# A change to a kernel

A Trainium2 kernel in raw Bass. Each change is traced through the code before it is run; then its result is given, and at the end why.

## The inputs

From the reference program:

~~~python
kernel_name = 'mk_decoder_postln_d1_seqx_r8_446aa3'
~~~

The reference program's inputs, by name, type and shape:

~~~text
x: float32 [8, 256, 128]
ctx_1024: float32 [8, 512, 128]
mask_BxS2_bk0: bool [8, 512]
L0_attn_q_proj_weight: float32 [128, 128]
L0_attn_k_proj_weight: float32 [128, 128]
L0_attn_v_proj_weight: float32 [128, 128]
L0_attn_o_proj_weight: float32 [128, 128]
L0_xattn_g1: float32 [128]
L0_xattn_b1: float32 [128]
L0_xattn_g2: float32 [128]
L0_xattn_b2: float32 [128]
L0_xattn_Wq: float32 [128, 1024]
L0_xattn_Wkv: float32 [128, 2048]
L0_xattn_Wout: float32 [1024, 128]
L0_ffn_w_router: float32 [128, 8]
L0_ffn_w1: float32 [8, 128, 256]
L0_ffn_w3: float32 [8, 128, 256]
L0_ffn_w2: float32 [8, 256, 128]
L0_ffn_sw1: float32 [128, 256]
L0_ffn_sw3: float32 [128, 256]
L0_ffn_sw2: float32 [256, 128]
~~~

## The kernel

This version passes the check below. Parts that the changes do not touch are left out, as marked.

~~~python
from contextlib import ExitStack
from functools import partial
import concourse.bass as bass
from concourse import mybir
ALU = mybir.AluOpType
ACT = mybir.ActivationFunctionType
AX = mybir.AxisListType
F32 = mybir.dt.float32
F32R = mybir.dt.float32r
U8 = mybir.dt.uint8
U32 = mybir.dt.uint32
P = 128
BANK = 512
SLOTS = 3
O_BANK = 2 * SLOTS
BIG = 1e30
EPS = 1e-5
class Shared:
    pass
class Order:
    def __init__(self, batches, units, starts):
        self.batches = batches
        due = []
        for kind, (count, first) in starts.items():
            for i in range(count):
                at = first + i * units / count
                due.append((at % units, kind, int(-(at // units)), i))
        due.sort(key=lambda d: d[0])
        self.steps = [d[1:] for d in due]
        assert all(-1 <= rel <= 1 for _, rel, _ in self.steps)
    def window(self, w):
        return [s for s in self.steps if 0 <= w + s[1] < self.batches]
    def run(self, engine, emit, unroll):
        def one(w, value):
            for kind, rel, i in self.window(w):
                emit(kind, value + rel, (w + rel) % 2, i)
        one(-1, -1)
        one(0, 0)
        with engine.Fori(0, (self.batches - 2) // unroll) as turn:
            for n in range(unroll):
                one(1 + n, turn * unroll + 1 + n)
        one(self.batches - 1, self.batches - 1)
        one(self.batches, self.batches)
class Turns:
    def __init__(self, order, kinds, places):
        self.batches, self.places = order.batches, places
        self.mine = [s for s in order.steps if s[0] in kinds]
        assert len(self.mine) % places == 0
        self.at = {(kind, i): n for n, (kind, _, i) in enumerate(self.mine)}
    def place(self, kind, i):
        return self.at[kind, i] % self.places
    def before(self, kind, batch, i):
        while True:
            n = self.at[kind, i]
            rel = self.mine[n][1]
            kind, rel2, i = self.mine[n - self.places]
            batch = batch + (rel2 - rel - (n < self.places))
            if not isinstance(batch, int) or 0 <= batch < self.batches:
                return kind, batch, i
            if batch < -2:
                return None
def hold(dve, place):
    dve.memset(place, 0.0)
def wait(engine, semaphore, count):
    if not isinstance(count, int) or count > 0:
        engine.wait_ge(semaphore, count)
def decoder_layer(nc, x, ctx, mask, wq, wk, wv, wo, g1, b1, g2, b2, xwq, xwkv, xwout,
                  w_router, w1, w3, w2, sw1, sw3, sw2, out):
    B, S, D = x.shape
    C = ctx.shape[1]
    T = S // P
    CT = C // P
    KT = CT + T
    KEYS = C + S
    SH = 16
    SD = D // SH
    SG = 4
    XH = 16
    XD = xwq.shape[1] // XH
    PAIRS = XH // 2
    INNER = XH * XD
    E, _, HID = w1.shape
    HB = HID // P
    NE = E + 1
    assert D == P and XD == 64 and SD == 8 and S == 2 * P and HB == 2
    top = ExitStack()
    def sem(name):
        return top.enter_context(nc.semaphore(name))
    def sb(stack, name, shape, dt=F32):
        return stack.enter_context(nc.sbuf_tensor(name, shape, dt))
    with top:
        ps = top.enter_context(nc.psum_tensor("ps", [P, 8, BANK], F32))
        def slot(s, n=2 * BANK, at=0):
            return ps[:, 2 * s:2 * s + 2, :].rearrange("p a b -> p (a b)")[:, at:at + n]
        ident = sb(top, "ident", [P, P])
        ones = sb(top, "ones", [P, S])
        state = sb(top, "state", [P, B * T, D])
        stats = sb(top, "stats", [P, B * KT, 6])
        mean = sb(top, "mean", [P, B * KT])
        rstd = sb(top, "rstd", [P, B * KT])
        var = sb(top, "var", [P, B * KT])
        tmp = sb(top, "tmp", [P, B * KT])
        gb = sb(top, "gb", [P, 4])
        w_rt = sb(top, "w_rt", [P, E])
        w_up = sb(top, "w_up", [P, 2, NE, HID])
        w_down = sb(top, "w_down", [P, NE, HB, D])
        cross = ExitStack()
        top.enter_context(cross)
        ctx_all = sb(cross, "ctx_all", [P, B * CT, D])
        keep_all = sb(cross, "keep_all", [P, B, C // 4], U32)
        wk_hi = sb(cross, "wk_hi", [P, INNER], F32R)
        wk_lo = sb(cross, "wk_lo", [P, INNER], F32R)
        wv_hi = sb(cross, "wv_hi", [P, INNER], F32R)
        wv_lo = sb(cross, "wv_lo", [P, INNER], F32R)
        wq_hi = sb(cross, "wq_hi", [P, INNER], F32R)
        wq_lo = sb(cross, "wq_lo", [P, INNER], F32R)
        wout = sb(cross, "wout", [P, PAIRS, D])
        m = Shared()
        m.x, m.ctx, m.mask, m.wq, m.wk, m.wv = x, ctx, mask, wq, wk, wv
        m.wo, m.g1, m.b1, m.g2, m.b2, m.xwq = wo, g1, b1, g2, b2, xwq
        m.xwkv, m.xwout, m.w_router, m.w1, m.w3, m.w2 = xwkv, xwout, w_router, w1, w3, w2
        m.sw1, m.sw3, m.sw2, m.B, m.S, m.D = sw1, sw3, sw2, B, S, D
        m.T, m.C, m.CT, m.KT, m.KEYS, m.SH = T, C, CT, KT, KEYS, SH
        m.SD, m.SG, m.XH, m.XD, m.PAIRS, m.INNER = SD, SG, XH, XD, PAIRS, INNER
        m.E, m.NE, m.HID, m.HB, m.ident, m.ones = E, NE, HID, HB, ident, ones
        m.state, m.stats, m.mean, m.rstd, m.gb, m.w_rt = state, stats, mean, rstd, gb, w_rt
        m.ctx_all, m.keep_all, m.wk_hi, m.wk_lo, m.wv_hi, m.wv_lo = ctx_all, keep_all, wk_hi, wk_lo, wv_hi, wv_lo
        m.wq_hi, m.wq_lo, m.wout, m.w_up, m.w_down = wq_hi, wq_lo, wout, w_up, w_down
        m.loaded_up, m.loaded_down = sem("loaded_up"), sem("loaded_down")
        self_attention(nc, sem, sb, ps, m)
        normalize(nc, sem, "n1", B * T, state, stats, mean, rstd, var, tmp, T, CT, KT, whole=True, again=True)
        cross_attention(nc, sem, sb, ps, slot, m)
        normalize(nc, sem, "n2", B * T, state, stats, mean, rstd, var, tmp, T, CT, KT)
        cross.close()
        experts(nc, sem, sb, ps, slot, m)
        normalize(nc, sem, "n3", B * T, state, stats, mean, rstd, var, tmp, T, CT, KT, out=out)
def normalize(nc, sem, name, tiles, state, stats, mean, rstd, var, tmp, T, CT, KT,
              whole=False, again=False, out=None):
    chain = sem(name + "_chain")
    var_ready = sem(name + "_var_ready")
    std_ready = sem(name + "_std_ready")
    bias_ready = sem(name + "_bias_ready")
    act_tiles = sem(name + "_act_tiles")
    stored = sem(name + "_stored")
    rows = stats[:, :, :].rearrange("p (b k) s -> p b k s", k=KT)
    def per_tile(a, everything):
        v = a[:, :].rearrange("p (b k) -> p b k", k=KT)
        return v if everything else v[:, :, CT:KT]
    rounds = [whole] + [False] * again
    with nc.Block() as block:
        @block.vector
        def _(dve):
            count = [0]
            def link(instruction):
                count[0] += 1
                instruction.then_inc(chain, 1)
                dve.wait_ge(chain, count[0])
            def moments(everything):
                st = rows if everything else rows[:, :, CT:KT, :]
                me, ve, mo, vo = (st[:, :, :, i] for i in (1, 2, 4, 5))
                m, v, t = (per_tile(a, everything) for a in (mean, var, tmp))
                link(dve.tensor_tensor(t, me, mo, ALU.subtract))
                link(dve.tensor_tensor(t, t, t, ALU.mult))
                link(dve.tensor_tensor(v, ve, vo, ALU.add))
                link(dve.tensor_scalar(v, v, 1.0 / P, EPS, ALU.mult, ALU.add))
                link(dve.tensor_scalar(t, t, 0.25, None, ALU.mult))
                link(dve.tensor_tensor(m, me, mo, ALU.add))
                link(dve.tensor_scalar(m, m, 0.5, None, ALU.mult))
                dve.tensor_tensor(v, v, t, ALU.add).then_inc(var_ready, 1)
            def reciprocal_root(n, everything):
                v, t, r = (per_tile(a, everything) for a in (var, tmp, rstd))
                dve.wait_ge(std_ready, n)
                link(dve.reciprocal(r, r))
                link(dve.tensor_tensor(t, r, r, ALU.mult))
                link(dve.tensor_tensor(t, t, v, ALU.mult))
                link(dve.tensor_scalar(t, t, -0.5, 1.5, ALU.mult, ALU.add))
                link(dve.tensor_tensor(r, r, t, ALU.mult))
            def at(i):
                return (i // T) * KT + CT + i % T
            for n, everything in enumerate(rounds):
                moments(everything)
                reciprocal_root(n + 1, everything)
                if n == 0:
# ... lines 184 to 186 left out
                    for i in range(0, tiles, 2):
                        last = dve.tensor_scalar(state[:, i, :], state[:, i, :], mean[:, at(i):at(i) + 1],
                                                 rstd[:, at(i):at(i) + 1], ALU.subtract, ALU.mult)
                        if out is not None or i == tiles - 2:
                            last.then_inc(chain, 1)
                            count[0] += 1
                    dve.wait_ge(chain, count[0])
                    if again:
                        for i in range(0, tiles, 2):
# ... lines 196 to 201 left out
        def _(act):
            for n, everything in enumerate(rounds):
                act.wait_ge(var_ready, n + 1)
                nc.scalar.activation(per_tile(rstd, everything), per_tile(var, everything),
                                     ACT.Sqrt).then_inc(std_ready, 1)
                if n == 0:
                    act.wait_ge(bias_ready, 1)
                    for i in range(1, tiles, 2):
                        at = (i // T) * KT + CT + i % T
                        nc.scalar.activation(state[:, i, :], state[:, i, :], ACT.Identity, scale=rstd[:, at:at + 1],
                                             bias=tmp[:, at:at + 1]).then_inc(act_tiles, 1)
        if out is not None:
            @block.sync
            def _(sp):
                rows_out = out.rearrange("b (j p) d -> p (b j) d", p=P)
                step = 2 * T
                for i in range(0, tiles, step):
                    sp.wait_ge(chain, 12 + (i + step) // 2)
                    sp.wait_ge(act_tiles, (i + step) // 2)
                    sp.dma_start(rows_out[:, i:i + step, :], state[:, i:i + step, :]).then_inc(stored, 16)
                sp.wait_ge(stored, 16 * (tiles // step))
def self_attention(nc, sem, sb, ps, m):
    B, S, D, T, C, CT, KT = m.B, m.S, m.D, m.T, m.C, m.CT, m.KT
    SH, SD, SG, INNER = m.SH, m.SD, m.SG, m.INNER
    ident, state, stats, gb = m.ident, m.state, m.stats, m.gb
    ctx_all, keep_all, wout, w_rt = m.ctx_all, m.keep_all, m.wout, m.w_rt
    SCALE = float(SD) ** -0.5
    HG = SH // SG
    PV_COLS = 3 * P
    RING = 8
    MASKED = 4
    BANKS = 6
    def bank(s, n=BANK, at=0):
        return ps[:, s, at:at + n]
# ... lines 236 to 274 left out
    cross_lo = sem("a_cross_lo")
    full = {k: sem(f"a_{k}_full") for k in ("T", "K", "Q", "V", "S", "PT", "R", "OUT")}
    xh_done, x_ready = sem("a_xh_done"), sem("a_x_ready")
    kh_done, k_ready = sem("a_kh_done"), sem("a_k_ready")
# ... lines 279 to 291 left out
    def taken(kind, batch, i):
        if kind == "PT":
            return (pt_dve if i % 2 else pt_act), batch * (SH // 2) + i // 2 + 1
        semaphore, per, steps = {
            "T": (x_ready, 1, 1), "K": (k_ready, SG, 1), "Q": (q_ready, SG, 1), "V": (v_ready, T, 1),
            "S": (masked_ready, SH * T, T), "R": (rsum_t_ready, SG, 1), "OUT": (added, 1, 1)}[kind]
        return semaphore, batch * per + (i + 1) * steps
    pe_order = Order(B, SH, {
        "S": (SH, -0.5), "PT": (SH, 4.75), "K": (SG, -3.5), "Q": (SG, -4), "V": (T, -4),
        "T": (1, -5), "R": (SG, 9.75), "PV": (SG, 9.5), "OUT": (1, 24)})
    dve_order = Order(B, SH, {
        "S": (SH, -0.5), "K": (SG, -3.5), "Q": (SG, -4.25), "PT": (SH // 2, 5.5),
        "XLO": (1, -5.25), "RECIP": (SG, 5.75), "NORM": (SG, 10), "OUT": (1, 23.5),
        "STATS": (1, 28), "V": (T, -4.5)})
    act_order = Order(B, SH, {
        "EXP": (SH, 3), "PT": (SH // 2, 6.75), "K": (SG, -1.75), "Q": (SG, -3), "R": (SG, 11.25),
        "T": (1, -3.5)})
    pool_order = Order(B, SH, {
        "Q_HEAD": (SH, 1.25), "WIDE": (SG, 10.75)})
    banks = Turns(pe_order, full, BANKS)
    x_rows = m.x.rearrange("b (j p) d -> b p j d", p=P)
    with nc.Block() as block:
        @block.sync
        def _(sp):
            for i, w in enumerate((m.wq, m.wk, m.wv, m.wo)):
                sp.dma_start(raw[:, i, :], w).then_inc(loaded_w, 16)
            def load(kind, b, par, i):
                wait(sp, added, b - 1)
                wait(sp, loaded_x, 16 * b)
                sp.dma_start(x_in[:, par, :, :], x_rows[b]).then_inc(loaded_x, 16)
            Order(B, SH, {"LOAD": (1, -SH)}).run(sp, load, 2)
            for n, (shared, routed) in enumerate(((m.sw1, m.w1), (m.sw3, m.w3))):
                sp.dma_start(m.w_up[:, n, 0, :], shared).then_inc(m.loaded_up, 16)
# ... lines 325 to 330 left out
        def _(pool):
# ... lines 332 to 335 left out
            pool.affine_select(out=ident[:, :], in_=ident[:, :], compare_op=ALU.not_equal, fill=1.0,
                               base=0, pattern=[[-1, P]], channel_multiplier=1).then_inc(consts, 1)
            pool.affine_select(out=causal[:, P:S], in_=causal[:, P:S], compare_op=ALU.is_ge, fill=BIG,
                               base=0, pattern=[[-1, P]], channel_multiplier=1).then_inc(consts, 1)
            dst = ((m.wk_lo[:, :], raw_kv[:, 0:INNER], m.wk_hi[:, :]),
                   (m.wv_lo[:, :], raw_kv[:, INNER:2 * INNER], m.wv_hi[:, :]),
# ... lines 342 to 345 left out
            def emit(kind, b, par, i):
                if kind == "Q_HEAD":
# ... lines 348 to 350 left out
                    pool.tensor_tensor(q_head[:, i % 4, :], q_parts[:, g % 2, :].bitcast(F32),
                                       head_of[:, i % HG:i % HG + 1].broadcast_to([P, S]),
                                       ALU.mult).then_inc(q_head_ready, 1)
                if kind == "WIDE":
                    n = b * SG + i
                    wait(pool, full["R"], n - 1)
                    pool.wait_ge(rsum_ready, n + 1)
                    src = rsum[:, i % 2, :, :].rearrange("p t h -> p (t h)").unsqueeze(2)
                    pool.tensor_tensor(rsum_wide[:, i % 2, :, :, :].rearrange("p t h c -> p (t h) c"),
                                       m.ones[:, :].rearrange("p (a c) -> p a c", c=32),
                                       src.broadcast_to([P, T * HG, 32]), ALU.mult).then_inc(wide_ready, 1)
            pool_order.run(pool, emit, 2)
        @block.scalar
        def _(act):
# ... lines 365 to 377 left out
            def emit(kind, b, par, i):
# ... lines 379 to 381 left out
                if kind in ("K", "Q"):
# ... lines 383 to 385 left out
                    nc.scalar.activation(round_kq[:, "KQ".index(kind), :], bank(banks.place(kind, i), S),
                                         ACT.Copy).then_inc(done, 1)
                if kind == "EXP":
                    n, g = b * SH + i, i // HG
                    wait(act, full["PT"], n - 3)
                    if i % HG == 0:
                        wait(act, rsum_ready, b * SG + g - 1)
                    for j, (lo, hi) in enumerate(((0, P), (P, PV_COLS))):
                        act.wait_ge(masked_ready, T * n + j + 1)
                        r = i % MASKED
                        nc.scalar.activation(probs[:, i % 4, lo:hi], masked[:, r, lo:hi], ACT.Exp,
                                             scale=-1.0, bias=low[:, r, j:j + 1],
                                             accum_out=sums[:, g % 2, j, i % HG:i % HG + 1]).then_inc(exp_done, 1)
                if kind == "PT":
                    g, h = 2 * i // HG, 2 * i
                    act.wait_ge(full["PT"], b * SH + h + 1)
                    wait(act, pv_done, b * SG + g - 1)
                    nc.scalar.activation(probs_t[:, h % RING, :], bank(banks.place("PT", h), PV_COLS),
                                         ACT.Copy).then_inc(pt_act, 1)
                if kind == "R":
                    act.wait_ge(full["R"], b * SG + i + 1)
                    wait(act, heads_ready, b * SG + i - 1)
                    nc.scalar.activation(rsum_t[:, i % 2, :], bank(banks.place("R", i), S), ACT.Copy).then_inc(rsum_t_ready, 1)
            act_order.run(act, emit, 2)
        @block.vector
        def _(dve):
            count = [0]
            def link(instruction):
                count[0] += 1
                instruction.then_inc(setup, 1)
                dve.wait_ge(setup, count[0])
            dve.memset(vals[:, :, :, :, :], 0.0)
            dve.memset(wo_pad[:, :, :], 0.0)
# ... lines 419 to 440 left out
            def emit(kind, b, par, i):
# ... lines 442 to 462 left out
                if kind == "S":
# ... lines 464 to 468 left out
                    for j, (lo, hi) in enumerate(((0, P), (P, PV_COLS))):
                        dve.tensor_tensor_reduce(masked[:, r, lo:hi], bank(s, hi - lo, j * S),
                                                 causal[:, S - (hi - lo):S], 1.0, 3e38, ALU.add, ALU.min,
                                                 low[:, r, j:j + 1]).then_inc(masked_ready, 1)
                if kind == "PT":
                    g, h = 2 * i // HG, 2 * i + 1
                    dve.wait_ge(full["PT"], b * SH + h + 1)
                    wait(dve, pv_done, b * SG + g - 1)
                    dve.tensor_copy(probs_t[:, h % RING, :], bank(banks.place("PT", h), PV_COLS)).then_inc(pt_dve, 1)
                if kind == "RECIP":
                    n = b * SG + i
                    dve.wait_ge(exp_done, T * HG * (n + 1))
                    wait(dve, wide_ready, n - 1)
                    dve.reciprocal(rsum[:, i % 2, :, :], sums[:, i % 2, :, :]).then_inc(rsum_ready, 1)
                if kind == "NORM":
                    n = b * SG + i
                    dve.wait_ge(rsum_t_ready, n + 1)
                    dve.wait_ge(pv_done, n + 1)
                    if i == 0:
                        wait(dve, full["OUT"], b)
                    dve.tensor_tensor(heads_t[:, i, :], ps[:, O_BANK + i % 2, 0:S], rsum_t[:, i % 2, :],
                                      ALU.mult).then_inc(heads_ready, 1)
                if kind == "OUT":
                    dve.wait_ge(full["OUT"], b + 1)
                    dve.tensor_tensor(state[:, bass.ds(b * T, T), :],
                                      bank(banks.place("OUT", 0), T * D).rearrange("p (t d) -> p t d", t=T),
                                      x_in[:, par, :, :], ALU.add).then_inc(added, 1)
                if kind == "STATS":
# ... lines 497 to 501 left out
                    last.then_inc(measured, 1)
            dve_order.run(dve, emit, 2)
        @block.tensor
        def _(pe):
# ... lines 506 to 515 left out
            def emit(kind, b, par, i):
                if kind in full:
                    s = banks.place(kind, i)
                    earlier = banks.before(kind, b, i)
                    if earlier:
                        wait(pe, *taken(*earlier))
                if kind == "T":
                    pe.wait_ge(loaded_x, 16 * (b + 1))
                    for j in range(T):
                        last = nc.tensor.transpose(bank(s, P, j * P), x_in[:, par, j, :], ident[:, :])
                    last.then_inc(full["T"], 1)
                if kind in ("K", "Q", "V"):
                    pe.wait_ge(weights, 1)
                    pe.wait_ge(x_ready, b + 1)
                if kind in ("K", "Q"):
                    wh, wl = (a[:, i, :, :].rearrange("p r c -> p (r c)")
                              for a in ((ak_hi, ak_lo) if kind == "K" else (aq_hi, aq_lo)))
                    nc.tensor.matmul(bank(s, S), wh, xt_hi[:, par, :], start=True, stop=False)
                    nc.tensor.matmul(bank(s, S), wh, xt_lo[:, par, :], start=False, stop=False)
                    nc.tensor.matmul(bank(s, S), wl, xt_hi[:, par, :], start=False, stop=True).then_inc(full[kind], 1)
                if kind == "V":
                    wh, wl = wt_hi[:, 2, :], wt_lo[:, 2, :]
                    xh, xl = (a[:, par, i * P:(i + 1) * P] for a in (xt_hi, xt_lo))
                    nc.tensor.matmul(bank(s, D), xh, wh, start=True, stop=False)
                    nc.tensor.matmul(bank(s, D), xh, wl, start=False, stop=False)
                    nc.tensor.matmul(bank(s, D), xl, wh, start=False, stop=True).then_inc(full["V"], 1)
                if kind == "S":
                    pe.wait_ge(k_ready, b * SG + i // HG + 1)
                    pe.wait_ge(q_head_ready, b * SH + i + 1)
                    for j in range(T):
                        last = nc.tensor.matmul(bank(s, S, j * S), q_head[:, i % 4, j * P:(j + 1) * P],
                                                k_parts[:, i // HG, :], start=True, stop=True)
                    last.then_inc(full["S"], 1)
                if kind == "PT":
                    pe.wait_ge(exp_done, T * (b * SH + i + 1))
                    for j in range(3):
                        last = nc.tensor.transpose(bank(s, P, j * P), probs[:, i % 4, j * P:(j + 1) * P], ident[:, :])
                    last.then_inc(full["PT"], 1)
                if kind == "PV":
                    n = b * SG + i
                    pe.wait_ge(pt_act, (n + 1) * HG // 2)
                    pe.wait_ge(pt_dve, (n + 1) * HG // 2)
                    pe.wait_ge(v_ready, T * (b + 1))
                    wait(pe, heads_ready, n - 1)
                    for kt, lo in ((0, 0), (1, P)):
                        for j in range(HG):
                            h = i * HG + j
                            last = nc.tensor.matmul(ps[32 * j:32 * j + 32, O_BANK + i % 2, lo:S],
                                                    vals[:, par, kt, h, :],
                                                    probs_t[:, h % RING, kt * S:kt * S + S - lo],
                                                    start=(kt == 0), stop=(kt == 1), skip_group_check=True)
                    last.then_inc(pv_done, 1)
                if kind == "R":
                    pe.wait_ge(wide_ready, b * SG + i + 1)
                    for j in range(T):
                        last = nc.tensor.transpose(bank(s, P, j * P),
                                                   rsum_wide[:, i % 2, j, :, :].rearrange("p h c -> p (h c)"), ident[:, :])
                    last.then_inc(full["R"], 1)
                if kind == "OUT":
                    pe.wait_ge(weights, 2)
                    pe.wait_ge(heads_ready, SG * (b + 1))
                    for j in range(T):
                        for g in range(SG):
                            last = nc.tensor.matmul(bank(s, D, j * D), heads_t[:, g, j * P:(j + 1) * P], wo_t[:, g, :],
                                                    start=(g == 0), stop=(g == SG - 1))
                    last.then_inc(full["OUT"], 1)
            pe_order.run(pe, emit, 2)
    mem.close()
def cross_attention(nc, sem, sb, ps, slot, m):
    B, S, D, T, C, CT, KT, KEYS = m.B, m.S, m.D, m.T, m.C, m.CT, m.KT, m.KEYS
    XH, XD, PAIRS = m.XH, m.XD, m.PAIRS
    ident, state, stats, mean, rstd, gb = m.ident, m.state, m.stats, m.mean, m.rstd, m.gb
    UNITS = XH * T
    Q_SCALE = -float(XD) ** -0.5
    mem = ExitStack()
    bar = sb(mem, "bar", [P, 2, KEYS])
    normed = sb(mem, "normed", [P, KT, D])
    y = sb(mem, "y", [P, KEYS])
    k_raw = sb(mem, "k_raw", [P, KEYS])
    y_hi = sb(mem, "y_hi", [P, 2, KEYS], F32R)
    y_lo = sb(mem, "y_lo", [P, 2, KEYS], F32R)
    vals = sb(mem, "xvals", [P, 2, KT, 4 * XD])
    k_parts = sb(mem, "xk_parts", [P, 2, 2, KEYS], F32R)
    q_parts = sb(mem, "xq_parts", [P, 2, 2, S], F32R)
    masked = sb(mem, "xmasked", [P, 4, KEYS])
    spare = sb(mem, "xspare", [P, 4])
    low = sb(mem, "xlow", [P, 4])
    probs = sb(mem, "xprobs", [P, 4, KEYS])
    sums = sb(mem, "xsums", [P, 4, 2, T])
    rsum = sb(mem, "xrsum", [P, 2, 2, T])
    rsum_wide = sb(mem, "xrsum_wide", [P, 2, T, 2, XD])
    rsum_t = sb(mem, "xrsum_t", [P, 2, S])
    probs_t = sb(mem, "xprobs_t", [P, 4, KT, T, P])
    heads_t = sb(mem, "xheads_t", [P, PAIRS, S])
    bar_zeroed = sem("x_bar_zeroed")
    bar_ready = sem("x_bar_ready")
    normed_ready = sem("x_normed_ready")
    full = {k: sem(f"x_{k}_full") for k in ("TC", "TX", "K", "Q", "V", "S0", "S1", "PT", "R", "OUT")}
    yc_ready, yx_ready = sem("x_yc_ready"), sem("x_yx_ready")
    yh_done, y_split = sem("x_yh_done"), sem("x_y_split")
    k_out = sem("x_k_out")
    kh_done, k_ready = sem("x_kh_done"), sem("x_k_ready")
    qh_done, q_ready = sem("x_qh_done"), sem("x_q_ready")
    v_ready = sem("x_v_ready")
    masked_ready = sem("x_masked_ready")
    exp_done = sem("x_exp_done")
    pt_act, pt_dve = sem("x_pt_act"), sem("x_pt_dve")
    rsum_ready = sem("x_rsum_ready")
    wide_ready = sem("x_wide_ready")
    rsum_t_ready = sem("x_rsum_t_ready")
    pv_done = sem("x_pv_done")
    heads_ready = sem("x_heads_ready")
    added = sem("x_added")
    measured = sem("x_measured")
    def taken(kind, batch, i):
        if kind == "PT":
            return (pt_dve if i % 2 else pt_act), batch * (UNITS // 2) + i // 2 + 1
        if kind in ("S0", "S1"):
            return masked_ready, batch * UNITS + 2 * i + "01".index(kind[1]) + 1
        semaphore, per = {
            "TC": (yc_ready, 1), "TX": (yx_ready, 1), "K": (k_out, PAIRS), "Q": (q_ready, PAIRS),
            "V": (v_ready, PAIRS), "R": (rsum_t_ready, PAIRS), "OUT": (added, 1)}[kind]
        return semaphore, batch * per + i + 1
    pe_order = Order(B, UNITS, {
        "S0": (UNITS // 2, -2.25), "S1": (UNITS // 2, -2.25), "K": (PAIRS, -5.75), "Q": (PAIRS, -7.25), "V": (PAIRS, -4),
        "R": (PAIRS, 5.25), "PV": (PAIRS, 5), "PT": (UNITS, 0.75), "OUT": (1, 37.75),
        "TC": (1, -23), "TX": (1, -26)})
    dve_order = Order(B, UNITS, {
        "S": (UNITS, -1.75), "Q": (PAIRS, -6), "HI": (PAIRS, -4.25), "RECIP": (PAIRS, 2.5),
        "NORM": (PAIRS, 9.25), "PT": (UNITS // 2, 2.25), "OUT": (1, 38.5), "NORMED": (1, -26.75),
        "BAR": (1, -26), "Y": (1, -19)})
    act_order = Order(B, UNITS, {
        "K": (PAIRS, -5), "Q": (PAIRS, -6.75), "V": (PAIRS, -3.25), "R": (PAIRS, 5.5),
        "PT": (UNITS // 2, 1.25), "EXP": (UNITS, -1), "TC": (1, -22.75), "TX": (1, -26)})
    pool_order = Order(B, UNITS, {
        "LO": (PAIRS, -17.5), "WIDE": (PAIRS, -9.25), "Y": (1, -25)})
    NARROW = ("Q", "R", "TX", "OUT")
    wide = Turns(pe_order, [k for k in full if k not in NARROW], SLOTS)
    narrow = Turns(pe_order, NARROW, 1)
    NARROW_BANK, HEADS_BANK = O_BANK, O_BANK + 1
    def narrow_bank(n, at=0):
        return ps[:, NARROW_BANK, at:at + n]
    with nc.Block() as block:
        @block.gpsimd
        def _(pool):
            turns = Turns(pool_order, ("LO", "Y", "WIDE"), 1)
            def finished(kind, batch, i):
                semaphore, per = {"LO": (k_ready, PAIRS), "Y": (y_split, 1), "WIDE": (wide_ready, PAIRS)}[kind]
                return semaphore, batch * per + i + 1
            def emit(kind, b, par, i):
                earlier = turns.before(kind, b, i)
                if earlier:
                    wait(pool, *finished(*earlier))
                if kind == "LO":
                    pool.wait_ge(kh_done, b * PAIRS + i + 1)
                    pool.tensor_tensor(k_parts[:, i % 2, 1, :], k_raw[:, :],
                                       k_parts[:, i % 2, 0, :].bitcast(F32), ALU.subtract).then_inc(k_ready, 1)
                if kind == "Y":
                    pool.wait_ge(yh_done, b + 1)
                    pool.tensor_tensor(y_lo[:, par, :], y[:, :], y_hi[:, par, :].bitcast(F32),
                                       ALU.subtract).then_inc(y_split, 1)
                if kind == "WIDE":
                    n = b * PAIRS + i
                    pool.wait_ge(rsum_ready, n + 1)
                    wait(pool, full["R"], n - 1)
                    for j in range(T):
                        last = pool.tensor_tensor(rsum_wide[:, i % 2, j, :, :],
                                                  m.ones[:, 0:P].rearrange("p (a c) -> p a c", c=XD),
                                                  rsum[:, i % 2, :, j:j + 1].broadcast_to([P, 2, XD]), ALU.mult)
                    last.then_inc(wide_ready, 1)
            pool_order.run(pool, emit, 2)
        @block.scalar
        def _(act):
            def emit(kind, b, par, i):
                if kind in ("TC", "TX"):
                    act.wait_ge(full[kind], b + 1)
                    wait(act, y_split, b)
                    lo, hi, g, ready = {"TC": (0, C, 0, yc_ready), "TX": (C, KEYS, 2, yx_ready)}[kind]
                    nc.scalar.activation(y[:, lo:hi], (narrow_bank(hi - lo) if kind == "TX" else slot(wide.place(kind, 0), hi - lo)), ACT.Identity,
                                         scale=gb[:, g:g + 1], bias=gb[:, g + 1:g + 2]).then_inc(ready, 1)
                if kind == "K":
                    act.wait_ge(full["K"], b * PAIRS + i + 1)
                    wait(act, k_ready, b * PAIRS + i)
                    nc.scalar.activation(k_raw[:, :], slot(wide.place("K", i), KEYS), ACT.Copy).then_inc(k_out, 1)
                if kind == "Q":
                    act.wait_ge(full["Q"], b * PAIRS + i + 1)
                    wait(act, full["S1"], b * XH + 2 * (i - 1))
                    nc.scalar.activation(q_parts[:, i % 2, 0, :], narrow_bank(S),
                                         ACT.Copy, scale=Q_SCALE).then_inc(qh_done, 1)
                if kind == "V":
                    act.wait_ge(full["V"], b * PAIRS + i + 1)
                    wait(act, pv_done, b * PAIRS + i // 2 * 2 - 2)
                    half = slice(i % 2 * (KT // 2), (i % 2 + 1) * (KT // 2))
                    nc.scalar.activation(vals[:, i // 2 % 2, half, :].rearrange("p k c -> p (k c)"),
                                         slot(wide.place("V", i), KT // 2 * 4 * XD), ACT.Copy).then_inc(v_ready, 1)
                if kind == "EXP":
                    pair, n = i // 4, b * UNITS + i
                    wait(act, full["PT"], n - 3)
                    if i % 4 == 0:
                        wait(act, rsum_ready, b * PAIRS + pair - 3)
                    act.wait_ge(masked_ready, n + 1)
                    nc.scalar.activation(probs[:, i % 4, :], masked[:, i % 4, :], ACT.Exp, scale=-1.0,
                                         bias=low[:, i % 4:i % 4 + 1],
                                         accum_out=sums[:, pair % 4, i % 2, i // 2 % 2:i // 2 % 2 + 1]).then_inc(exp_done, 1)
                if kind == "PT":
                    act.wait_ge(full["PT"], b * UNITS + 2 * i + 1)
                    wait(act, pv_done, b * PAIRS + i // 2 - 1)
                    nc.scalar.activation(probs_t[:, 2 * (i // 2 % 2), :, i % 2, :],
                                         slot(wide.place("PT", 2 * i), KEYS).rearrange("p (k t) -> p k t", k=KT),
                                         ACT.Copy).then_inc(pt_act, 1)
                if kind == "R":
                    act.wait_ge(full["R"], b * PAIRS + i + 1)
                    wait(act, heads_ready, b * PAIRS + i - 1)
                    nc.scalar.activation(rsum_t[:, i % 2, :], narrow_bank(S), ACT.Copy).then_inc(rsum_t_ready, 1)
            act_order.run(act, emit, 2)
        @block.vector
        def _(dve):
            dve.memset(bar[:, :, C:KEYS], 0.0).then_inc(bar_zeroed, 1)
            def emit(kind, b, par, i):
                if kind == "NORMED":
                    wait(dve, full["TX"], b)
                    wait(dve, full["TC"], b)
                    for j in range(KT):
                        src = (m.ctx_all[:, bass.ds(b * CT + j, 1), :] if j < CT
                               else state[:, bass.ds(b * T + j - CT, 1), :])
                        last = dve.tensor_scalar(normed[:, j:j + 1, :], src, mean[:, bass.ds(b * KT + j, 1)],
                                                 rstd[:, bass.ds(b * KT + j, 1)], ALU.subtract, ALU.mult)
                    last.then_inc(normed_ready, 1)
                if kind == "BAR":
                    wait(dve, masked_ready, (b - 1) * UNITS)
                    dve.tensor_scalar(bar[:, par:par + 1, 0:C], m.keep_all[:, bass.ds(b, 1), :].bitcast(U8), -BIG, BIG,
                                      ALU.mult, ALU.add).then_inc(bar_ready, 1)
                if kind == "Y":
                    dve.wait_ge(yc_ready, b + 1)
                    dve.wait_ge(yx_ready, b + 1)
                    dve.tensor_copy(y_hi[:, par, :], y[:, :]).then_inc(yh_done, 1)
                if kind == "HI":
                    dve.wait_ge(k_out, b * PAIRS + i + 1)
                    wait(dve, full["S1"], b * XH + 2 * (i - 1))
                    dve.tensor_copy(k_parts[:, i % 2, 0, :], k_raw[:, :]).then_inc(kh_done, 1)
                if kind == "Q":
                    dve.wait_ge(qh_done, b * PAIRS + i + 1)
                    dve.scalar_tensor_tensor(out=q_parts[:, i % 2, 1, :], in0=narrow_bank(S),
                                             scalar=Q_SCALE, in1=q_parts[:, i % 2, 0, :].bitcast(F32),
                                             op0=ALU.mult, op1=ALU.subtract).then_inc(q_ready, 1)
                if kind == "S":
                    n = b * UNITS + i
                    dve.wait_ge(bar_zeroed, 1)
                    if i == 0:
                        dve.wait_ge(bar_ready, b + 1)
                    dve.wait_ge(full["S1"], b * XH + i // 2 + 1)
                    wait(dve, exp_done, n - 3)
                    hold(dve, spare[:, i % 4:i % 4 + 1])
                    dve.tensor_tensor_reduce(masked[:, i % 4, :], slot(wide.place(f"S{i % 2}", i // 2), KEYS), bar[:, par, :], 1.0, 3e38,
                                             ALU.add, ALU.min, low[:, i % 4:i % 4 + 1]).then_inc(masked_ready, 1)
                if kind == "PT":
                    dve.wait_ge(full["PT"], b * UNITS + 2 * i + 2)
                    wait(dve, pv_done, b * PAIRS + i // 2 - 1)
                    dve.tensor_copy(probs_t[:, 2 * (i // 2 % 2) + 1, :, i % 2, :],
                                    slot(wide.place("PT", 2 * i + 1), KEYS).rearrange("p (k t) -> p k t", k=KT)
                                    ).then_inc(pt_dve, 1)
                if kind == "RECIP":
                    n = b * PAIRS + i
                    dve.wait_ge(exp_done, 4 * (n + 1))
                    wait(dve, wide_ready, n - 1)
                    dve.reciprocal(rsum[:, i % 2, :, :], sums[:, i % 4, :, :]).then_inc(rsum_ready, 1)
                if kind == "NORM":
                    n = b * PAIRS + i
                    dve.wait_ge(rsum_t_ready, n + 1)
                    dve.wait_ge(pv_done, n + 1)
                    if i == 0:
                        wait(dve, full["OUT"], b)
                    dve.tensor_tensor(heads_t[:, i, :], ps[:, HEADS_BANK, 0:S], rsum_t[:, i % 2, :],
                                      ALU.mult).then_inc(heads_ready, 1)
                if kind == "OUT":
                    dve.wait_ge(full["OUT"], b + 1)
                    tokens = state[:, bass.ds(b * T, T), :]
                    dve.tensor_tensor(tokens, narrow_bank(T * D).rearrange("p (t d) -> p t d", t=T), tokens,
# ... lines 794 to 797 left out
                    last.then_inc(measured, 1)
            dve_order.run(dve, emit, 2)
        @block.tensor
        def _(pe):
            wk_hi, wk_lo, wv_hi, wv_lo = m.wk_hi, m.wk_lo, m.wv_hi, m.wv_lo
            def emit(kind, b, par, i):
                if kind in full:
# ... lines 805 to 807 left out
                    if earlier:
                        wait(pe, *taken(*earlier))
                if kind in ("TC", "TX"):
                    pe.wait_ge(normed_ready, b + 1)
                    for n, j in enumerate(range(CT) if kind == "TC" else range(CT, KT)):
                        last = nc.tensor.transpose((narrow_bank if kind == "TX" else partial(slot, s))(P, n * P), normed[:, j, :], ident[:, :])
                    last.then_inc(full[kind], 1)
                if kind == "K":
# ... lines 816 to 830 left out
                if kind == "V":
# ... lines 832 to 840 left out
                    last.then_inc(full["V"], 1)
                if kind == "S1":
                    pair, t = i // 2, i % 2
                    pe.wait_ge(k_ready, b * PAIRS + pair + 1)
                    pe.wait_ge(q_ready, b * PAIRS + pair + 1)
                    places = wide.place("S0", i), s
                    for lo, hi in ((0, C), (C, KEYS)):
                        for n, (qp, kp) in enumerate(((0, 0), (0, 1), (1, 0))):
                            for h in range(2):
                                rows = slice(h * XD, (h + 1) * XD)
                                last = nc.tensor.matmul(slot(places[h], hi - lo, lo),
                                                        q_parts[rows, pair % 2, qp, t * P:(t + 1) * P],
                                                        k_parts[rows, pair % 2, kp, lo:hi], start=n == 0, stop=n == 2)
                    last.then_inc(full["S1"], 1)
                if kind == "PT":
                    pe.wait_ge(exp_done, b * UNITS + i + 1)
                    for j in range(KT):
                        last = nc.tensor.transpose(slot(s, P, j * P), probs[:, i % 4, j * P:(j + 1) * P], ident[:, :])
                    last.then_inc(full["PT"], 1)
                if kind == "PV":
                    n = b * PAIRS + i
                    pe.wait_ge(pt_act, 2 * (n + 1))
# ... lines 863 to 873 left out
                if kind == "R":
# ... lines 875 to 878 left out
                    last.then_inc(full["R"], 1)
                if kind == "OUT":
                    pe.wait_ge(heads_ready, PAIRS * (b + 1))
                    for t in range(T):
                        for pair in range(PAIRS):
                            last = nc.tensor.matmul(narrow_bank(D, t * D), heads_t[:, pair, t * P:(t + 1) * P],
                                                    m.wout[:, pair, :], start=(pair == 0), stop=(pair == PAIRS - 1))
                    last.then_inc(full["OUT"], 1)
            pe_order.run(pe, emit, 2)
    mem.close()
def experts(nc, sem, sb, ps, slot, m):
    B, S, D, T, CT, KT, E, NE, HID, HB = m.B, m.S, m.D, m.T, m.CT, m.KT, m.E, m.NE, m.HID, m.HB
    ident, state, stats, w_rt, w_up, w_down = m.ident, m.state, m.stats, m.w_rt, m.w_up, m.w_down
    TILES = B * T
# ... lines 893 to 922 left out
    def taken(kind, batch, i):
        if kind == "H":
            return hidden_ready, batch * NE + i + 1
        return summed, (batch * NE + i + 1) * T
    LAG = 2
    order = Order(B, NE, {"H": (NE, 0), "Y": (NE, LAG)})
    slots = Turns(order, full, SLOTS)
    with nc.Block() as block:
        @block.gpsimd
        def _(pool):
            for e in range(E):
                last = pool.memset(index[:, :, e:e + 1], float(e - E))
            last.then_inc(index_ready, 1)
            for e in range(NE):
                pool.wait_ge(up_hi_done, e + 1)
                pool.tensor_tensor(up_lo[:, :, e, :], w_up[:, :, e, :], up_hi[:, :, e, :].bitcast(F32),
                                   ALU.subtract).then_inc(up_ready, 1)
# ... lines 940 to 951 left out
            def emit(kind, b, par, i):
                if kind == "H":
                    n, s = b * NE + i, slots.place(kind, i)
                    act.wait_ge(full["H"], n + 1)
                    wait(act, hidden_ready, n - 2)
                    nc.scalar.activation(silu[:, i % 3, :],
                                         slot(s, HB * S), ACT.Silu).then_inc(silu_done, 1)
            order.run(act, emit, 1)
        @block.vector
        def _(dve):
            count = [0]
            def link(instruction):
                count[0] += 1
                instruction.then_inc(chain, 1)
                dve.wait_ge(chain, count[0])
            for n in range(TILES // 8):
                cols = slice(n * 8 * P, (n + 1) * 8 * P)
# ... lines 969 to 1062 left out
INPUTS = ["x", "ctx_1024", "mask_BxS2_bk0", "L0_attn_q_proj_weight", "L0_attn_k_proj_weight",
# ... lines 1064 to 1066 left out
def kernel(**inputs):
    import numpy as np
    from concourse import bacc
    from concourse.bass_utils import run_bass_kernel_spmd
    nc = bacc.Bacc("TRN2", target_bir_lowering=False, num_devices=1)
    arrays, args = {}, []
    for name in INPUTS:
# ... lines 1074 to 1077 left out
        args.append(nc.dram_tensor(f"in_{name}", a.shape, mybir.dt.from_np(a.dtype), kind="ExternalInput").ap())
    out = nc.dram_tensor("out", inputs["x"].shape, F32, kind="ExternalOutput").ap()
# ... lines 1080 to 1082 left out
~~~

## The check

Each version is built for the chip and then run in the instruction-level simulator with its race detector on. The run must end, and the outputs must be finite and agree with the reference within bounds. A version can fail by a data race, a semaphore race, a deadlock, NaN or inf, wrong values, a read of memory that it has not written, or a refusal by the build. The simulator fills memory that was never written with NaN and refuses most reads of bytes that still belong to an earlier tile.

## Change 1, to the kernel above

~~~diff
--- before.py
+++ after.py
@@ -41,6 +41,17 @@
                 one(1 + n, turn * unroll + 1 + n)
         one(self.batches - 1, self.batches - 1)
         one(self.batches, self.batches)
+class Sequence(Order):
+    def __init__(self, batches, rounds, counts, pattern):
+        self.batches = batches
+        self.steps = []
+        for p in range(rounds):
+            for kind, n in pattern(p):
+                rel, i = divmod(n, counts[kind])
+                self.steps.append((kind, rel, i))
+        for kind, count in counts.items():
+            assert sorted(i for k, _, i in self.steps if k == kind) == list(range(count)), kind
+        assert all(-1 <= rel <= 1 for _, rel, _ in self.steps)
 class Turns:
     def __init__(self, order, kinds, places):
         self.batches, self.places = order.batches, places
@@ -636,19 +647,43 @@
             "TC": (yc_ready, 1), "TX": (yx_ready, 1), "K": (k_out, PAIRS), "Q": (q_ready, PAIRS),
             "V": (v_ready, PAIRS), "R": (rsum_t_ready, PAIRS), "OUT": (added, 1)}[kind]
         return semaphore, batch * per + i + 1
-    pe_order = Order(B, UNITS, {
-        "S0": (UNITS // 2, -2.25), "S1": (UNITS // 2, -2.25), "K": (PAIRS, -5.75), "Q": (PAIRS, -7.25), "V": (PAIRS, -4),
-        "R": (PAIRS, 5.25), "PV": (PAIRS, 5), "PT": (UNITS, 0.75), "OUT": (1, 37.75),
-        "TC": (1, -23), "TX": (1, -26)})
-    dve_order = Order(B, UNITS, {
-        "S": (UNITS, -1.75), "Q": (PAIRS, -6), "HI": (PAIRS, -4.25), "RECIP": (PAIRS, 2.5),
-        "NORM": (PAIRS, 9.25), "PT": (UNITS // 2, 2.25), "OUT": (1, 38.5), "NORMED": (1, -26.75),
-        "BAR": (1, -26), "Y": (1, -19)})
-    act_order = Order(B, UNITS, {
-        "K": (PAIRS, -5), "Q": (PAIRS, -6.75), "V": (PAIRS, -3.25), "R": (PAIRS, 5.5),
-        "PT": (UNITS // 2, 1.25), "EXP": (UNITS, -1), "TC": (1, -22.75), "TX": (1, -26)})
-    pool_order = Order(B, UNITS, {
-        "LO": (PAIRS, -17.5), "WIDE": (PAIRS, -9.25), "Y": (1, -25)})
+    def pe_round(p):
+        yield from (("S0", 2 * p), ("S1", 2 * p), ("PT", 4 * p - 2), ("Q", p + 1), ("K", p + 1), ("PT", 4 * p - 1),
+                    ("V", p + 1))
+        if p == 4:
+            yield "TC", 1
+        yield from (("S0", 2 * p + 1), ("S1", 2 * p + 1), ("PT", 4 * p), ("PV", p - 1), ("PT", 4 * p + 1), ("R", p - 1))
+        if p == 1:
+            yield "OUT", -1
+        if p == 3:
+            yield "TX", 1
+    def dve_round(p):
+        if p == 2:
+            yield from (("OUT", -1), ("NORMED", 1), ("BAR", 1))
+        if p == 5:
+            yield "Y", 1
+        yield from (("S", 4 * p), ("S", 4 * p + 1), ("PT", 2 * p - 1), ("RECIP", p - 1), ("NORM", p - 2),
+                    ("Q", p + 1), ("HI", p + 1))
+        yield from (("S", 4 * p + 2), ("S", 4 * p + 3), ("PT", 2 * p))
+    def act_round(p):
+        yield "R", p - 2
+        if p == 4:
+            yield "TX", 1
+        yield from (("PT", 2 * p - 1), ("Q", p + 1), ("EXP", 4 * p), ("K", p + 1), ("EXP", 4 * p + 1), ("V", p + 1))
+        if p == 4:
+            yield "TC", 1
+        yield from (("PT", 2 * p), ("EXP", 4 * p + 2), ("EXP", 4 * p + 3))
+    def pool_round(p):
+        if p == 5:
+            yield "Y", 1
+        yield from (("WIDE", p - 1), ("LO", p + 1))
+    once = {"OUT": 1, "TC": 1, "TX": 1}
+    pairs = {"K": PAIRS, "Q": PAIRS, "V": PAIRS, "R": PAIRS}
+    pe_order = Sequence(B, PAIRS, {**once, **pairs, "S0": XH, "S1": XH, "PT": UNITS, "PV": PAIRS}, pe_round)
+    dve_order = Sequence(B, PAIRS, {"S": UNITS, "PT": XH, "Q": PAIRS, "HI": PAIRS, "RECIP": PAIRS, "NORM": PAIRS,
+                                    "OUT": 1, "NORMED": 1, "BAR": 1, "Y": 1}, dve_round)
+    act_order = Sequence(B, PAIRS, {**pairs, "PT": XH, "EXP": UNITS, "TC": 1, "TX": 1}, act_round)
+    pool_order = Sequence(B, PAIRS, {"LO": PAIRS, "WIDE": PAIRS, "Y": 1}, pool_round)
     NARROW = ("Q", "R", "TX", "OUT")
     wide = Turns(pe_order, [k for k in full if k not in NARROW], SLOTS)
     narrow = Turns(pe_order, NARROW, 1)
~~~

### Trace

1. Hunks.
- Hunk 1 adds `Sequence(Order)`. It fills `steps` from a per-round pattern through `divmod(n, counts[kind])` and has two asserts. It touches no memory.
- Hunk 2 replaces the four cross-attention orders with eight rounds each. It alters the emission order on PE, DVE, ACT and Pool. Through `Turns` it also alters which wide slot (three pairs of PSUM banks) each kind gets, and the order of users of the one narrow bank. No emit body, buffer or semaphore changes.

2. Does it build? `UNITS = XH*T = 32` and `PAIRS = 8`.
- PE `PT` gets 4p-2, 4p-1, 4p, 4p+1. Round 0 gives -2, -1, which become 30, 31 with rel -1. Round 7 ends at 29. All 32 are covered once.
- `K`, `Q`, `V` at p+1 give 1..8, where 8 becomes 0 with rel 1. `NORM` and ACT `R` at p-2 give 6, 7 with rel -1.
- `("OUT", -1)` becomes (-1, 0), and `TC`, `TX`, `Y` become (1, 0).
- DVE and ACT `PT` at 2p-1, 2p cover 16. `S` and `EXP` cover 32.
- Each counts key appears in its pattern, so both asserts hold.
- Wide steps number 10 per round plus one `TC`: 81 = 3*27, so `len(self.mine) % places == 0` holds. Narrow and Pool have one place.

3. Wide order in round p: S0(2p), S1(2p), PT(4p-2), K(p+1), PT(4p-1), V(p+1), [TC if p=4], S0(2p+1), S1(2p+1), PT(4p), PT(4p+1). Each waits for the user three places back. Can that close a cycle?
- S0(2p) waits for S1(2p-1), `masked_ready` 4p: DVE S(4p-1), in DVE round p-1.
- S1(2p) waits for PT(4p-4): ACT PT(2p-2), late in ACT round p-1.
- PT(4p-2) waits for PT(4p-3): DVE PT(2p-2), last in DVE round p-1.
- K(p+1) waits for S(4p), the first S in DVE round p; that needs `exp_done` 4p-3, from round p-1.
- PT(4p-1) waits for S(4p+1), which needs `exp_done` 4p-2.
- V(p+1) waits for ACT PT(2p-1), which follows R(p-2).
- S0(2p+1) waits for ACT K(p+1), after EXP(4p). S1(2p+1) waits for DVE PT(2p-1). PT(4p) waits for ACT V. PT(4p+1) waits for S(4p+2).
Every source is reached without a later PE item, so no cycle appears here.

4. Round 4 shifts by one. TC waits for K(5). S0(9) waits for DVE PT(7), S1(9) for ACT V(5), PT(16) for `yc_ready`, and PT(17) for S0(9). ACT emits TC right after V(5) and before PT(8), so `yc_ready` comes. The next round's S0(10) still follows S1(9).

5. ACT and DVE inside round p.
- ACT Q(p+1) needs S1 count 2p, met in round p-1, and `full["Q"]`. PE Q(p+1) needs ACT R(p-2), which opens the ACT round.
- ACT EXP(4p) needs PT count 4p-3. ACT K(p+1) needs LO(p), from Pool round p-1. EXP(4p+2) needs PT(4p-2) and S(4p+2).
- DVE S(4p+2) follows RECIP(p-1) (`exp_done` 4p, the previous round), NORM(p-2) (ACT R(p-2) and PV(p-2)), Q(p+1) and HI(p+1) (ACT Q and K, which do not need S(4p+2)).
- DVE PT(2p) needs PE PT(4p+1), which needs S(4p+2) and EXP(4p+1). Both are earlier in their queues.

6. Can the narrow bank stall? It carries Q(p+1), R(p-1) in each round.
- R(p-1) waits for DVE Q(p+1). Q(p+2) waits for ACT R(p-1) at the start of ACT round p+1.
- Round 1: OUT waits for ACT R(0), which opens ACT round 2. To get there ACT needs EXP(7) and PT(2), fed by S1(3) and PT(4), both ahead of OUT on PE. OUT also needs `heads_ready` 8 for the previous batch: NORM(7) is DVE round 1. DVE OUT opens DVE round 2 and PE Q(3) waits for `added`.
- Round 3: TX waits for ACT R(2), at the start of ACT round 4. ACT TX comes next, and PE Q(5) waits for `yx_ready`. ACT PT(7) after it needs PE PT(14), which precedes Q(5).
The chain advances.

7. Pool. Y in round 5 waits for `yh_done` from DVE Y, which opens DVE round 5 and needs ACT TX and TC of round 4. WIDE(p-1) needs RECIP(p-1), ahead of HI(p+1) on DVE. LO(p+1) then gets `kh_done`. Closed.

8. Buffers whose safety might have rested on the old timing.
- `q_parts` and `k_parts`: the waits on S1 count `b * XH + 2 * (i - 1)` cover pair i-2, the last user of i%2. `k_raw`: ACT K waits for the previous `k_ready`.
- `probs`, `masked`: `full["PT"]` n-3 and `exp_done` n-3 cover index n-4. `sums`: `rsum_ready` pair-3 covers pair-4.
- `probs_t`: `pv_done` pair-1 covers PV(pair-2). `vals`: V(2j) needs PV(2j-3), the last reader of that half of `vals`; PE emits it a round earlier.
- `rsum`, `rsum_wide`, `rsum_t` wait on `wide_ready`, `full["R"]` and `heads_ready` at n-1, covering n-2.
- `y_hi[par]`: Y(b+1) overwrites what K, Q, V of batch b-1 read. Those precede TC(b+1) on PE; the Trainium skill's TensorE page says matmuls complete in program order, and Y waits for `yc_ready`, behind that TC. Closed.
- `bar`: BAR(b) waits `masked_ready` (b-1)*UNITS, all of batch b-2.
- `heads_t`: NORM(0) waits `full["OUT"]`, b. It is in DVE round 2, after PE OUT in round 1.

9. PSUM conflicts. The skill's PSUM page makes two engines on one bank and quadrant an error, reads included. Narrow Q is read by ACT, then by DVE behind `qh_done`, and freed only by `q_ready`. Each S or PT slot has one reader. S0 and S1 get adjacent, different places, and S0's wait is issued just before S1's matmuls write both. PV's waits on the heads bank lie partly in left-out lines; emission gives NORM(p-2) in DVE round p before it is needed by PV(p-1), so either form of wait is satisfiable.

10. Edge windows. In window -1 only rel 1 steps of batch 0 run: NORMED, BAR, TX, TC, Q/K/V(0), Y, HI(0), LO(0); PE emits TX in round 3 and TC in round 4 after DVE's NORMED of round 2. In window 0, S0(0) steps back in `before` past batch -1 to the last real user of its place. In window B, OUT skips R(0) and Q(2) of batch B and lands on R(7), released by ACT round 1. In the loop the oldest counts are nonnegative, as wrapped predecessors have rel 0. Counts are all per batch and per index, each kind still in ascending order on its engine.

11. Nothing survives as a fault. The riskiest change is the narrow bank across OUT, where PE waits on ACT's next round; ACT's opening `yield "R", p - 2` closes it. Left-out PE lines for K, Q, V and PV keep a little doubt. The forecast is a pass.

Verdict before the run: it passes the check (chance of passing: 88 in 100).

### Result

The version passed the check. It also gave the right result on a Trainium2 chip.

## Why change 1 passed

A near version deadlocked:

~~~text
DeadlockException: Deadlock detected!
simulate(): machine quiescent with 5 timeline(s) still parked — deadlock:
  Core 0: DVE waits for PE, PE waits for DVE.
  The program has branches, so an instruction said to be still to come may never run.
  Core 0: DVE is stuck at I-6419 (EventSemaphore, just before kernel.py:811): x_PT_full (Sem156) is 39 and must be >= 40. PE I-8597 (Matmult, kernel.py:895) adds 1 on each pass of its loop, and PE is stuck in that loop at I-8877; 97 more instructions would add to it.
[cut]
~~~

From that version to this one:

~~~diff
--- before.py
+++ after.py
@@ -660,11 +660,9 @@
     def dve_round(p):
         if p == 2:
-            yield from (("NORMED", 1), ("BAR", 1))
+            yield from (("OUT", -1), ("NORMED", 1), ("BAR", 1))
         if p == 5:
             yield "Y", 1
         yield from (("S", 4 * p), ("S", 4 * p + 1), ("PT", 2 * p - 1), ("RECIP", p - 1), ("NORM", p - 2),
                     ("Q", p + 1), ("HI", p + 1))
-        if p == 2:
-            yield "OUT", -1
         yield from (("S", 4 * p + 2), ("S", 4 * p + 3), ("PT", 2 * p))
     def act_round(p):
~~~

The narrow bank across `OUT` was the tightest place. `narrow = Turns(pe_order, NARROW, 1)` gives that bank one place. PE's narrow order is Q(2), R(0), `OUT` in round 1, then Q(3) in round 2. So before Q(3) PE waits for `added`, which only DVE's `OUT` raises.

DVE must therefore reach `OUT` without needing Q(3) or anything PE emits after it. This version yields `("OUT", -1)` at the head of DVE round 2. It needs only `full["OUT"]`, from PE round 1, so it runs and PE goes on.

The near version put `OUT` behind PT(3) and Q(3). Its message has DVE waiting for `x_PT_full` >= 40. That is `b * UNITS + 2 * i + 2` with b = 1, i = 3: DVE PT(3), the `2 * p - 1` of round 2. It needs PE PT(7), emitted after Q(3) and K(3). The count is 39, so PT(6) was done. PE is likely held at Q(3) on `added`; the message names I-8877, but not its wait. In window 0 `OUT` falls on batch -1 and is skipped, so batch 1 is the first place to hang.

The rule comes from the code: a wait that DVE issues before `OUT` must not need PE's Q(3), the consumer of `added`, or an item that PE queues behind it. The message fits it: DVE waits for PE, and PE waits for DVE.

The trace in hindsight. Step 6 decided it: "DVE OUT opens DVE round 2 and PE Q(3) waits for `added`". Step 11 is incomplete in "ACT's opening `yield "R", p - 2` closes it": that releases R(0) so that PE's `OUT` can start, but Q(3) is freed by `("OUT", -1)` ahead of `S` and `PT` in DVE round 2. The near version left `act_round` unchanged and still hung. Step 5 never tests DVE PT(2p-1) against PE PT(4p-1), which sits behind Q(p+1); that is the edge where the near version stuck. Step 10 is false, without harm, in two places. In window 0, S0(0) finds no earlier user of its place: among the wide steps K(0), V(0) and `TC` of window -1 have indices 74, 76 and 46, which give places 2, 1 and 1, so `before` returns `None` for place 0 and PE does not wait. And not every wrapped predecessor has rel 0: on Pool, WIDE(7) in round 0 follows LO(0) of round 7, which has rel 1; its count is still positive. Other counts recomputed hold, such as 81 = 3*27 and `OUT` in window B landing on R(7). Step 9 rested on left-out PV lines; the pass settles that doubt for the simulator, and the right result on the chip is separate evidence.

To carry over. When an emission order is rewritten around a PSUM bank with one place, take each user's releasing step on its own engine and check that nothing queued before it there needs the writer's next use of the bank or an item the writer emits after it.
